# A change to a kernel

A Trainium2 kernel in Tile for eight cores. Each change is traced through the code before it is run; then its result is given, and at the end why.

## The inputs

From the reference program:

~~~python
kernel_name = 'mk_decoder_preln_d1_seqx_r4_81d2ee'
~~~

The reference program's inputs, by name, type and shape, before any split over the cores:

~~~text
x: bfloat16 [4, 512, 512]
ctx_2048: bfloat16 [4, 512, 512]
L0_attn_q_w: bfloat16 [512, 512]
L0_attn_q_b: bfloat16 [512]
L0_attn_k_w: bfloat16 [512, 512]
L0_attn_k_b: bfloat16 [512]
L0_attn_v_w: bfloat16 [512, 512]
L0_attn_v_b: bfloat16 [512]
L0_attn_o_w: bfloat16 [512, 512]
L0_attn_o_b: bfloat16 [512]
L0_ffn_W_up: bfloat16 [512, 512]
L0_ffn_W_down: bfloat16 [512, 512]
L0_ffn_W_gate: bfloat16 [8, 512]
L0_ffn_W_expert: bfloat16 [512, 512]
~~~

## The kernel

This version passes the check below.

~~~python
import numpy as np
import concourse.bass as bass
from concourse import mybir
from concourse.masks import make_identity
from concourse.kernels.custom_comms.operand import get_peer_info
from concourse.libnrt import ArmIdentity
from concourse.replica_groups import get_hbm_peer
BF = mybir.dt.bfloat16
F32 = mybir.dt.float32
AF = mybir.ActivationFunctionType
ALU = mybir.AluOpType
PAIR = ("core_a", "core_b")
SC = 32 ** -0.5
OWN0, OWN1, KA, KB = 0, 1, 2, 3
def input_shard_spec():
    return {"x": (PAIR, None, None), "ctx_2048": (PAIR, None, None)}
def kernel(tc, ins, outs):
    nc = tc.nc
    x, cx, out = ins["x"], ins["ctx_2048"], outs[0]
    W = {k: ins["L0_attn_%s_w" % k] for k in "qkvo"}
    Bi = {k: ins["L0_attn_%s_b" % k] for k in "qkvo"}
    gtab = np.zeros((2, 128, 2), np.float32)
    gtab[0, :, 1] = 1.0
    gtab[1, :, 0] = 1.0
    gate_dram = nc.inline_tensor(gtab, name="gate_table")
    with (
        tc.sbuf_pool(name="sb", bufs=1) as sb,
        tc.sbuf_pool(name="wk", bufs=2) as wk,
        tc.psum_pool(name="ps", bufs=2) as ps,
    ):
        xin = sb.tile([128, 2, 512], BF, name="xin")
        cin = sb.tile([128, 4, 512], BF, name="cin")
        wn = {}
        for k in ("k", "q", "v", "o", "up", "dn", "ex"):
            wn[k] = sb.tile([128, 4, 512], BF, name="wn_" + k)
        wg = sb.tile([8, 512], BF, name="wg")
        qb = sb.tile([128, 4], BF, name="qb")
        kb = sb.tile([128, 4], BF, name="kb")
        vb = sb.tile([128, 512], BF, name="vb")
        ob = sb.tile([1, 512], BF, name="ob")
        gates = sb.tile([128, 2], F32, name="gates")
        zero = sb.tile([128, 512], BF, name="zero")
        nc.vector.memset(zero[:], 0.0)
        ones = sb.tile([1, 128], BF, name="ones")
        nc.vector.memset(ones[:], 1.0)
        def wload(eng, k, src, n=1):
            v = src[:, :].rearrange("(g p) f -> p g f", p=128)
            s = 4 // n
            for i in range(n):
                eng.dma_start(out=wn[k][:, i * s:(i + 1) * s, :], in_=v[:, i * s:(i + 1) * s, :])
        pid0 = nc.sync.partition_id()
        hs = pid0 % 2
        offs = [hs * 128, 384 - hs * 128, 128 - hs * 128, 256 - hs * 256]
        wk_v = W["k"][:, :].rearrange("(g p) f -> p g f", p=128)
        nc.scalar.dma_start(out=wn["k"][:, 0:2, :], in_=wk_v[:, 0:2, :])
        for p in range(2):
            nc.sync.dma_start(out=xin[:, p, :], in_=x[0, bass.ds(offs[p], 128), :])
        nc.scalar.dma_start(out=wn["k"][:, 2:4, :], in_=wk_v[:, 2:4, :])
        wload(nc.sync, "q", W["q"], 2)
        warm = sb.tile([1, 1], F32, name="warm")
        nc.scalar.activation(warm[:], zero[0:1, 0:1], AF.Exp)
        wload(nc.sync, "v", W["v"])
        nc.sync.dma_start(out=kb[:], in_=Bi["k"][:].rearrange("(g p) -> p g", p=128))
        nc.sync.dma_start(out=qb[:], in_=Bi["q"][:].rearrange("(g p) -> p g", p=128))
        nc.sync.dma_start(out=vb[:], in_=Bi["v"][:].partition_broadcast(128))
        nc.sync.dma_start(out=gates[:], in_=gate_dram[bass.ds(hs, 1), :, :].rearrange("a p c -> (a p) c"))
        wload(nc.sync, "o", W["o"])
        nc.sync.dma_start(out=ob[:], in_=Bi["o"][:].rearrange("(a f) -> a f", a=1))
        for p in range(4):
            nc.sync.dma_start(out=cin[:, p, :], in_=cx[0, bass.ds(offs[p], 128), :])
        def late_loads():
            for k in ("up", "dn", "ex"):
                nc.gpsimd.memset(wn[k][0:1, 0, 0:1], 0.0)
            wload(nc.sync, "up", ins["L0_ffn_W_up"])
            wload(nc.sync, "dn", ins["L0_ffn_W_down"])
            wload(nc.sync, "ex", ins["L0_ffn_W_expert"])
            nc.sync.dma_start(out=wg[:], in_=ins["L0_ffn_W_gate"][:, :])
        ident = sb.tile([128, 128], BF, name="ident")
        make_identity(nc, ident[:])
        mb = sb.tile([128, 2, 128], BF, name="mb")
        nc.gpsimd.memset(mb[:], 0.0)
        nc.gpsimd.affine_select(mb[:], mb[:], [[0, 2], [1, 128]], ALU.is_ge, -1e30, base=0, channel_multiplier=-1)
        mhalf = sb.tile([128, 1], F32, name="mhalf")
        nc.gpsimd.memset(mhalf[:], -0.5)
        vaug = sb.tile([128, 2, 16, 33], BF, name="vaug")
        vaugR = sb.tile([128, 2, 16, 33], BF, name="vaugR")
        caug = sb.tile([128, 4, 16, 33], BF, name="caug")
        nc.gpsimd.memset(vaug[:, :, :, 32:33], 1.0)
        nc.gpsimd.memset(caug[:, :, :, 32:33], 1.0)
        vbg = sb.tile([128, 2, 16, 33], BF, name="vbg")
        cag = sb.tile([128, 16, 33], BF, name="cag")
        cbg = sb.tile([128, 16, 33], BF, name="cbg")
        hv = nc.vector.partition_id() % 2
        qsel_off = 128 - hv * 128
        early = sb.tile([1, 1], BF, name="early")
        nc.vector.tensor_copy(early[:], zero[0:1, bass.ds(qsel_off, 1)])
        def stats(parts, st=None):
            mv = wk.tile([128, 2], F32, name="mv", bufs=4)
            if st is None:
                st = wk.tile([128, len(parts), 6], F32, name="st%d" % len(parts), bufs=4)
                for i, s in enumerate(parts):
                    nc.vector.bn_stats(out=st[:, i, :], in_=s)
            nc.vector.bn_aggr(out=mv[:], in_=st[:].rearrange("p a b -> p (a b)"))
            ve = wk.tile([128, 1], F32, name="ve", bufs=4)
            nc.vector.tensor_scalar(ve[:], mv[:, 1:2], 1e-5, None, ALU.add)
            rs = wk.tile([128, 1], F32, name="rs", bufs=4)
            nc.gpsimd.tensor_tensor(rs[:], ve[:], mhalf[:], ALU.pow)
            return mv, rs
        def dummy(dst, n=1):
            for i in range(n):
                nc.tensor.matmul(dst, zero[:, 0:128], zero[:])
        def transpose4(dst, srcs, eng, tag="m", nd=0):
            t = ps.tile([128, 4, 128], BF, name=tag)
            for i, s in enumerate(srcs):
                nc.tensor.transpose(t[:, i, :], s, ident[:])
            if eng == "act":
                nc.scalar.copy(dst, t[:])
            else:
                nc.vector.tensor_copy(dst, t[:])
        def chunks(ap):
            return [ap[:, c * 128:(c + 1) * 128] for c in range(4)]
        wT = {k: sb.tile([128, 4, 512], BF, name="wT_" + k) for k in ("k", "q", "v", "o", "up", "dn")}
        def wtrans(k, g, eng):
            transpose4(wT[k][:, :, g * 128:(g + 1) * 128], chunks(wn[k][:, g, :]), eng)
        def wtrans2(k, a, eng, tag):
            t = ps.tile([128, 2, 4, 128], BF, name=tag)
            for g in range(2):
                for c in range(4):
                    nc.tensor.transpose(t[:, g, c, :], wn[k][:, 2 * a + g, c * 128:(c + 1) * 128], ident[:])
            dst = wT[k][:].rearrange("p c (g o) -> p g c o", g=4)[:, 2 * a:2 * a + 2]
            if eng == "act":
                nc.scalar.copy(dst, t[:])
            else:
                nc.vector.tensor_copy(dst, t[:])
        def trans16(dst, src, engs):
            t = ps.tile([128, 4, 4, 128], BF, name="s")
            for g in range(4):
                for c in range(4):
                    nc.tensor.transpose(t[:, g, c, :], src[:, g, c * 128:(c + 1) * 128], ident[:])
            for a in range(2):
                d = dst.rearrange("p c (g o) -> p g c o", g=4)[:, 2 * a:2 * a + 2]
                if engs[a] == "act":
                    nc.scalar.copy(d, t[:, 2 * a:2 * a + 2])
                else:
                    nc.vector.tensor_copy(d, t[:, 2 * a:2 * a + 2])
        xT = sb.tile([128, 4, 256], BF, name="xT")
        KT = sb.tile([128, 4, 256], BF, name="KT")
        KTR = sb.tile([128, 4, 256], BF, name="KTR")
        KTB = sb.tile([128, 4, 128], BF, name="KTB")
        QT = sb.tile([128, 4, 256], BF, name="QT")
        QS = sb.tile([128, 4, 128], BF, name="QS")
        cT = sb.tile([128, 4, 512], BF, name="cT")
        x2T = sb.tile([128, 4, 256], BF, name="x2T")
        def four(blocks, gp, rp, diag, nd, sel=False, pre=None):
            s = ps.tile([128, 2, 512], F32, name="s")
            dummy(s[:, 0, :], nd)
            if pre:
                pre()
            sv = s[:].rearrange("p i (g t q) -> p i g t q", g=2, t=2)
            for i in range(2):
                if not sel:
                    nc.tensor.matmul(sv[:, i, :, diag, :], ident[:], mb[:], start=True, stop=True)
            for gi in range(2):
                g = 2 * gp + gi
                for t, (K, q) in enumerate(blocks):
                    for i in range(2):
                        rr = slice(32 * (2 * rp + i), 32 * (2 * rp + i) + 32)
                        nc.tensor.matmul(sv[:, i, gi, t, :], K(rr, g), q(rr, g), start=sel, stop=True, skip_group_check=not sel)
            pt = wk.tile([128, 4, 2, 128], BF, name="p1", bufs=8)
            nc.scalar.activation(pt[:], s[:].rearrange("p i (g t q) -> p (i g) t q", g=2, t=2), AF.Exp, scale=SC)
            return pt
        def blk(tile, p):
            return lambda rr, g: tile[rr, g, p * 128:p * 128 + 128]
        def s1(gp, rp, nd=0):
            return four(((blk(KT, 0), blk(QT, 0)), (blk(KTB, 0), blk(QS, 0))), gp, rp, 0, nd)
        def s2(gp, rp, nd=0):
            return four(((blk(KT, 0), blk(QT, 1)), (blk(KT, 1), blk(QT, 1))), gp, rp, 1, nd, True)
        def s3(gp, rp, nd=0, pre=None):
            return four(((blk(cT, 0), blk(x2T, 0)), (blk(cT, KA), blk(x2T, 0))), gp, rp, 0, nd, pre=pre)
        def s5(rp, nd=0):
            s = ps.tile([128, 2, 512], F32, name="s")
            dummy(s[:, 0, :], nd)
            for g in range(4):
                for i in range(2):
                    rr = slice(32 * (2 * rp + i), 32 * (2 * rp + i) + 32)
                    nc.tensor.matmul(s[:, i, g * 128:g * 128 + 128], KTR[rr, g, 0:128], QT[rr, g, 128:256])
            pt = wk.tile([128, 8, 128], BF, name="p5")
            nc.scalar.activation(pt[:], s[:].rearrange("p i (g q) -> p (i g) q", g=4), AF.Exp, scale=SC)
            return pt
        def s4(g, rp, nd=0, pre=None):
            s = ps.tile([128, 2, 512], F32, name="s")
            dummy(s[:, 0, :], nd)
            if pre:
                pre()
            for i in range(2):
                nc.tensor.matmul(s[:, i, 128:256], ident[:], mb[:, 0, :], start=True, stop=True)
            for p in range(4):
                for i in range(2):
                    rr = slice(32 * (2 * rp + i), 32 * (2 * rp + i) + 32)
                    nc.tensor.matmul(s[:, i, p * 128:p * 128 + 128], cT[rr, g, p * 128:p * 128 + 128], x2T[rr, g, 128:256], start=False, stop=True, skip_group_check=True)
            pt = wk.tile([128, 2, 4, 128], BF, name="p4", bufs=8)
            nc.scalar.activation(pt[:].rearrange("p i t q -> p i (t q)"), s[:], AF.Exp, scale=SC)
            return pt
        def pv_mm(h0, nh, terms):
            acc = ps.tile([128, 512], F32, name="pv")
            av = acc[:, 0:nh * 33].rearrange("p (h d) -> p h d", d=33)
            for hi in range(nh):
                lst = terms(h0 + hi)
                for n, (l, rh) in enumerate(lst):
                    nc.tensor.matmul(av[:, hi, :], l, rh, start=n == 0, stop=n == len(lst) - 1)
            rl = wk.tile([128, nh, 1], F32, name="rl%d" % nh, bufs=4)
            nc.vector.reciprocal(rl[:], av[:, :, 32:33])
            return av, rl
        def norm(dst, av, rl):
            nc.vector.tensor_tensor(dst.rearrange("p (h d) -> p h d", d=32), av[:, :, 0:32],
                                    rl[:].to_broadcast([128, rl.shape[1], 32]), ALU.mult)
        def t1of(p1, h):
            g, r = h // 4, h % 4
            return p1[g // 2, r // 2], (r % 2) * 2 + g % 2
        def terms_self(q, p1, p2, p5):
            def f(h):
                g, r = h // 4, h % 4
                t1, idx = t1of(p1, h)
                if q == 0:
                    lst = [(t1[:, idx, 0, :], vaug[:, OWN0, h, :])]
                else:
                    t2, _ = t1of(p2, h)
                    lst = [(t2[:, idx, p, :], vaug[:, p, h, :]) for p in (OWN0, OWN1)]
                    lst.append((p5[r // 2][:, (r % 2) * 4 + g, :], vaugR[:, 0, h, :]))
                lst.append((t1[:, idx, 1, :], vbg[:, q, h, :]))
                return lst
            return f
        def terms_x(q, p3, p4):
            def f(h):
                g, r = h // 4, h % 4
                if q == 0:
                    t, idx = t1of(p3, h)
                    return [(t[:, idx, 0, :], caug[:, OWN0, h, :]), (t[:, idx, 1, :], cag[:, h, :])]
                t = p4[g, r // 2]
                return ([(t[:, r % 2, p, :], caug[:, p, h, :]) for p in (OWN0, OWN1, KA)]
                        + [(t[:, r % 2, KB, :], cbg[:, h, :])])
            return f
        x2 = [sb.tile([128, 512], F32, name="x2_%d" % q) for q in range(2)]
        om = [None, None]
        ctT = [None, None]
        cts = [None, None]
        def self_pv(q, hf, tf):
            if hf == 0:
                cts[q] = wk.tile([128, 512], BF, name="ct")
            av, rl = pv_mm(hf * 8, 8, tf)
            norm(cts[q][:, hf * 256:(hf + 1) * 256], av, rl)
        def self_T(q, nd=0):
            om[q] = ps.tile([128, 512], F32, name="m")
            dummy(om[q][:], nd)
            nc.tensor.matmul(om[q][:], ident[:], xin[:, q, :], start=True, stop=False)
            nc.tensor.matmul(om[q][:], ones[:], ob[:], start=False, stop=False)
            ctT[q] = wk.tile([128, 4, 128], BF, name="ctT")
            transpose4(ctT[q][:], chunks(cts[q][:]), "dve", "pv")
        def self_o(q):
            m = om[q]
            for c in range(4):
                nc.tensor.matmul(m[:], ctT[q][:, c, :], wT["o"][:, c, :], start=False, stop=c == 3)
            om[q] = (m, *stats([m[:]]))
        def self_norm(q):
            m, mv, rs = om[q]
            xn = wk.tile([128, 512], BF, name="xn2")
            nc.vector.tensor_scalar(xn[:], m[:], mv[:, 0:1], rs[:], ALU.subtract, ALU.mult)
            nc.scalar.copy(x2[q][:], m[:])
            return xn
        def self_tail_b(q, xn):
            transpose4(x2T[:, :, q * 128:(q + 1) * 128], chunks(xn[:]), "dve", "pv")
        mine0 = sb.tile([128, 512], BF, name="mine0")
        mine1 = [sb.tile([128, 256], BF, name="mine1%d" % n) for n in range(2)]
        mine = [[mine0[:, 0:256], mine0[:, 256:512]], [m[:] for m in mine1]]
        every0 = sb.tile([128, 8, 512], BF, name="every0")
        every1 = [sb.tile([128, 8, 256], BF, name="every1%d" % n) for n in range(2)]
        x3s = [sb.tile([128, 512], F32, name="x3_%d" % q) for q in range(2)]
        wgT = sb.tile([128, 4, 8], BF, name="wgT")
        x3st = [sb.tile([128, 4, 6], F32, name="x3st_%d" % q) for q in range(2)]
        def x_pv(q, h0, nh, tf):
            sl = slice(h0 * 32, (h0 + nh) * 32)
            ca = wk.tile([128, nh * 32], F32, name="ca%d" % nh, bufs=4)
            av, rl = pv_mm(h0, nh, tf)
            norm(ca[:], av, rl)
            nc.vector.tensor_tensor(x3s[q][:, sl], ca[:], x2[q][:, sl], ALU.add)
            for i in range(h0 // 4, (h0 + nh) // 4):
                nc.vector.bn_stats(out=x3st[q][:, i, :], in_=x3s[q][:, i * 128:(i + 1) * 128])
        def x_center(q):
            mv, rs = stats(None, x3st[q])
            xc = wk.tile([128, 512], BF, name="xc")
            nc.vector.tensor_scalar(xc[:], x3s[q][:], mv[:, 0:1], None, ALU.subtract)
            return xc, rs
        F = [{}, {}]
        def ffn_T(q, xc, rs, nd=0):
            f = F[q]
            f["rs"] = rs
            f["up"] = ps.tile([128, 4, 128], F32, name="m")
            dummy(f["up"][:].rearrange("p a b -> p (a b)"), nd)
            f["nT"] = wk.tile([128, 4, 128], BF, name="nT")
            transpose4(f["nT"][:], chunks(xc[:]), "dve")
        def ffn_lg(q):
            f, rs = F[q], F[q]["rs"]
            lg = ps.tile([128, 8], F32, name="pv")
            for c in range(4):
                nc.tensor.matmul(lg[:], f["nT"][:, c, :], wgT[:, c, :], start=c == 0, stop=c == 3)
            top = wk.tile([128, 8], F32, name="top")
            nc.vector.max(out=top[:], in_=lg[:])
            nm = wk.tile([128, 1], F32, name="nm")
            nc.vector.tensor_scalar(nm[:], top[:, 0:1], rs[:], -1.0, ALU.mult, ALU.mult)
            rw = wk.tile([128, 2], F32, name="rw")
            z = wk.tile([128, 1], F32, name="z")
            nc.scalar.activation(rw[:], top[:, 0:2], AF.Exp, bias=nm[:], scale=rs[:], accum_out=z[:])
            f["rw"], f["z"] = rw, z
        def ffn_lg2(q):
            f, rs, rw, z = F[q], F[q]["rs"], F[q]["rw"], F[q]["z"]
            rz = wk.tile([128, 1], F32, name="rz")
            nc.vector.reciprocal(rz[:], z[:])
            nc.vector.tensor_scalar(rz[:], rz[:], rs[:], None, ALU.mult)
            rn = wk.tile([128, 2], F32, name="rn")
            f["sw"] = wk.tile([128, 1], F32, name="sw")
            nc.vector.tensor_scalar(rn[:], rw[:], rz[:], 0.0, ALU.mult, ALU.add, accum_out=f["sw"][:])
        def ffn_up(q, o0, o1):
            f = F[q]
            for o in range(o0, o1):
                for c in range(4):
                    nc.tensor.matmul(f["up"][:, o, :], wT["up"][:, c, o * 128:(o + 1) * 128], f["nT"][:, c, :], start=c == 0, stop=c == 3)
            if o1 == 4:
                f["hT"] = wk.tile([128, 4, 128], BF, name="hT")
                if q == 0:
                    nc.vector.tensor_scalar(f["hT"][:], f["up"][:], 0.0, None, ALU.max)
                else:
                    nc.scalar.activation(f["hT"][:], f["up"][:], AF.Relu)
        def ffn_ex(q):
            f = F[q]
            ex = ps.tile([128, 512], F32, name="pv")
            for c in range(4):
                nc.tensor.matmul(ex[:], f["nT"][:, c, :], wn["ex"][:, c, :], start=c == 0, stop=c == 3)
            f["t1"] = wk.tile([128, 512], F32, name="t1")
            nc.vector.scalar_tensor_tensor(f["t1"][:], ex[:], f["sw"][:], x3s[q][:], ALU.mult, ALU.add)
        def ffn_dn(q):
            f = F[q]
            for n in range(2):
                sl = slice(n * 256, (n + 1) * 256)
                dn = ps.tile([128, 256], F32, name="m")
                for c in range(4):
                    nc.tensor.matmul(dn[:], f["hT"][:, c, :], wT["dn"][:, c, sl], start=c == 0, stop=c == 3)
                nc.vector.scalar_tensor_tensor(mine[q][n], dn[:], f["rs"][:], f["t1"][:, sl], ALU.mult, ALU.add)
        def kmm(g):
            mk = ps.tile([128, 256], F32, name="pv")
            for c in range(4):
                nc.tensor.matmul(mk[:], wT["k"][:, c, g * 128:(g + 1) * 128], xT[:, c, :], start=c == 0, stop=c == 3)
            nc.scalar.activation(KT[:, g, :], mk[:], AF.Identity, bias=kb[:, g:g + 1])
        def qmm(g):
            mq = ps.tile([128, 256], F32, name="m")
            for c in range(4):
                nc.tensor.matmul(mq[:], wT["q"][:, c, g * 128:(g + 1) * 128], xT[:, c, :], start=c == 0, stop=c == 3)
            nc.vector.tensor_scalar(QT[:, g, :], mq[:], qb[:, g:g + 1], None, ALU.add)
            nc.vector.tensor_copy(QS[:, g, :], QT[:, g, bass.ds(qsel_off, 128)])
        def vmm(p):
            m = ps.tile([128, 512], F32, name=("pv", "m")[p % 2])
            for c in range(4):
                nc.tensor.matmul(m[:], xT[:, c, p * 128:(p + 1) * 128], wT["v"][:, c, :], start=c == 0, stop=c == 3)
            nc.vector.tensor_tensor(
                vaug[:, p, :, 0:32], m[:].rearrange("p (h d) -> p h d", d=32),
                vb[:].rearrange("p (h d) -> p h d", d=32), ALU.add)
        def ctx_cast(p):
            nc.gpsimd.tensor_copy(caug[:, p, :, 0:32], cin[:, p, :].rearrange("p (h d) -> p h d", d=32))
        def ctx(p, eng):
            transpose4(cT[:, :, p * 128:(p + 1) * 128], chunks(cin[:, p, :]), eng)
        ov = out[:, :, :].rearrange("b (t p) f -> p b t f", p=128)
        bufs = [(mine0, every0), (mine1[0], every1[0]), (mine1[1], every1[1])]
        with tc.collective(replica_groups=[list(range(8))], shared_outs=[b[:] for _, b in bufs] + [KTR[:], vaugR[:]], sems=5) as cc:
            place = {}
            for k in range(128):
                place[ArmIdentity(k, n=128).logical] = ArmIdentity(k, n=128).pa
            def swap(dst, src, n):
                for arm in tc.SwitchCoreId([mybir.EngineType.Pool], n=128):
                    to = get_hbm_peer(arm.pa)
                    cc.remote_dma(dst, src, remote_sem=cc.sems[n], pid=to.peer_pid,
                                  routing_id=to.peer_routing_id, dma_engine_mask=to.peer_dma_mask)
                return 16
            def send(*ns):
                for arm in tc.SwitchCoreId([mybir.EngineType.Pool], n=128):
                    rank = arm.logical % 8
                    to = get_peer_info(arm.pa, place[arm.logical - rank])
                    for n in ns:
                        m, e = bufs[n]
                        cc.remote_dma(e[:, rank, :], m[:], remote_sem=cc.sems[n], pid=to.peer_pid,
                                      routing_id=to.peer_routing_id, dma_engine_mask=to.peer_dma_mask)
            def recv_store(n):
                e = bufs[n][1]
                for arm in tc.SwitchCoreId([mybir.EngineType.Pool], n=128):
                    base = arm.logical - arm.logical % 8
                    if arm.logical == base:
                        inc = sum(bin(get_peer_info(place[base + r], arm.pa).peer_dma_mask).count("1") for r in range(8))
                        cc.wait_inc(cc.sems[n], inc, acquire=[e[:]])
                with tc.If(pid0 == 0):
                    ev = e[:].rearrange("p (b h) f -> p b h f", h=2)
                    for h in range(2):
                        t = 3 - h if n else h
                        dst = ov[:, :, t, (n - 1) * 256:n * 256] if n else ov[:, :, t, :]
                        nc.sync.dma_start(out=dst, in_=ev[:, :, h, :])
            with tc.manual_schedule(engines={mybir.EngineType.PE, mybir.EngineType.Pool, mybir.EngineType.DVE, mybir.EngineType.Activation}):
                wz = ps.tile([128, 512], F32, name="pv")
                for i in range(5):
                    nc.tensor.matmul(wz[:], zero[:, 0:128], zero[:])
                def select(pt):
                    nc.gpsimd.affine_select(pt[:, :, 1, :], pt[:, :, 1, :], [[0, 4], [1, 128]], ALU.is_ge, 0.0, base=0, channel_multiplier=-1)
                p1, p2, p3, p4 = {}, {}, {}, {}
                wtrans2("k", 0, "act", "m")
                wtrans2("k", 1, "act", "pv")
                wtrans2("q", 0, "act", "m")
                wtrans2("q", 1, "act", "pv")
                sts, mvs, ves, rss, xns = [], [], [], [], []
                for p in range(2):
                    st = wk.tile([128, 6], F32, name="st")
                    nc.vector.bn_stats(out=st[:], in_=xin[:, p, :])
                    sts.append(st)
                for p in range(2):
                    mv = wk.tile([128, 2], F32, name="mvx")
                    nc.vector.bn_aggr(out=mv[:], in_=sts[p][:])
                    mvs.append(mv)
                for p in range(2):
                    ve = wk.tile([128, 1], F32, name="vex")
                    nc.vector.tensor_scalar(ve[:], mvs[p][:, 1:2], 1e-5, None, ALU.add)
                    rs = wk.tile([128, 1], F32, name="rsx")
                    nc.gpsimd.tensor_tensor(rs[:], ve[:], mhalf[:], ALU.pow)
                    rss.append(rs)
                for p in range(2):
                    xn = wk.tile([128, 512], BF, name="xn")
                    nc.vector.tensor_scalar(xn[:], xin[:, p, :], mvs[p][:, 0:1], rss[p][:], ALU.subtract, ALU.mult)
                    xns.append(xn)
                for p in range(2):
                    transpose4(xT[:, :, p * 128:(p + 1) * 128], chunks(xns[p][:]), "dve", "s")
                for g in range(4):
                    kmm(g)
                swap(KTR[:].rearrange("p g t -> p (g t)"), KT[:].rearrange("p g t -> p (g t)"), 3)
                cc.wait_inc(cc.sems[3], 16, acquire=[KTR[:]])
                for g in range(4):
                    qmm(g)
                p2[0, 0] = s2(0, 0)
                p2[0, 1] = s2(0, 1)
                ctx_cast(0)
                wtrans2("v", 0, "dve", "pv")
                wtrans2("v", 1, "dve", "m")
                select(p2[0, 0])
                p2[1, 0] = s2(1, 0)
                vmm(0)
                ctx_cast(1)
                select(p2[0, 1])
                p2[1, 1] = s2(1, 1)
                vmm(1)
                nc.vector.tensor_copy(KTB[:], KTR[:, :, bass.ds(qsel_off, 128)])
                swap(vaugR[:].rearrange("p t h d -> p (t h d)"), vaug[:].rearrange("p t h d -> p (t h d)"), 4)
                late_loads()
                select(p2[1, 0])
                ctx_cast(2)
                p1[0, 0] = s1(0, 0)
                select(p2[1, 1])
                ctx_cast(3)
                cc.wait_inc(cc.sems[4], 16, acquire=[vaugR[:]])
                wtrans("o", 0, "dve")
                p1[0, 1] = s1(0, 1)
                wtrans("o", 1, "dve")
                for j in range(2):
                    nc.vector.tensor_scalar(vbg[:, j], vaugR[:, bass.ds(1 - hv, 1)].rearrange("p a h d -> p (a h) d"), gates[:, j:j + 1], None, ALU.mult)
                p1[1, 0] = s1(1, 0)
                wtrans("o", 2, "dve")
                p1[1, 1] = s1(1, 1)
                wtrans("o", 3, "dve")
                nc.gpsimd.tensor_scalar(cag[:], caug[:, KA], gates[:, 0:1], None, ALU.mult)
                nc.gpsimd.tensor_scalar(cbg[:], caug[:, KB], gates[:, 1:2], None, ALU.mult)
                tf = terms_self(0, p1, p2, None)
                self_pv(0, 0, tf)
                p5 = [s5(0)]
                self_pv(0, 1, tf)
                p5.append(s5(1))
                trans16(cT[:], cin[:], ("act", "act"))
                self_T(0)
                self_o(0)
                tf = terms_self(1, p1, p2, p5)
                self_pv(1, 0, tf)
                self_pv(1, 1, tf)
                trans16(wT["up"][:], wn["up"][:], ("act", "act"))
                xn0 = self_norm(0)
                self_T(1)
                trans16(wT["dn"][:], wn["dn"][:], ("act", "act"))
                gm = ps.tile([128, 4, 8], BF, name="pv")
                for c in range(4):
                    nc.tensor.transpose(gm[:, c, :], wg[:, c * 128:(c + 1) * 128], ident[0:8, 0:8])
                nc.vector.tensor_copy(wgT[:], gm[:])
                self_tail_b(0, xn0)
                self_o(1)
                p3[0, 0] = s3(0, 0)
                p3[0, 1] = s3(0, 1)
                p3[1, 0] = s3(1, 0, 2)
                p3[1, 1] = s3(1, 1, 2)
                xn1 = self_norm(1)
                p4[0, 0] = s4(0, 0, 2, lambda: self_tail_b(1, xn1))
                tf = terms_x(0, p3, p4)
                p4[0, 1] = s4(0, 1, 1)
                x_pv(0, 0, 8, tf)
                p4[1, 0] = s4(1, 0, 1)
                x_pv(0, 8, 8, tf)
                xc, rs0 = x_center(0)
                p4[1, 1] = s4(1, 1, 2)
                p4[2, 0] = s4(2, 0, 1)
                ffn_T(0, xc, rs0)
                ffn_lg(0)
                ffn_up(0, 0, 2)
                p4[2, 1] = s4(2, 1)
                ffn_up(0, 2, 4)
                ffn_lg2(0)
                tf = terms_x(1, p3, p4)
                p4[3, 0] = s4(3, 0)
                ffn_ex(0)
                p4[3, 1] = s4(3, 1)
                x_pv(1, 0, 8, tf)
                ffn_dn(0)
                send(0)
                x_pv(1, 8, 4, tf)
                x_pv(1, 12, 4, tf)
                xc, rs1 = x_center(1)
                recv_store(0)
                ffn_T(1, xc, rs1, 8)
                ffn_lg(1)
                ffn_up(1, 0, 4)
                ffn_lg2(1)
                ffn_ex(1)
                ffn_dn(1)
                send(1, 2)
                recv_store(1)
                recv_store(2)
~~~

## The check

Each version is built for the chip and then run in the instruction-level simulator with its race detector on. The run must end, and the outputs must be finite and agree with the reference within bounds. A version can fail by a data race, a semaphore race, a deadlock, NaN or inf, wrong values, a read of memory that it has not written, or a refusal by the build. The simulator fills memory that was never written with NaN and refuses most reads of bytes that still belong to an earlier tile. Tile gives a tile its slot at its first write; tiles of one tag take their slots in the order in which the code first writes them, while other ready work may be reordered; a deadlock over slots is found when the kernel is built. The race detector takes semaphore waits and drains, with what follows from them, as order. Queue order serves between TensorE's matmuls and transposes, except in the row-tile case below; on another engine it does not order a compute instruction's write after an earlier compute instruction's read, whatever the distance. It also counts as data races, when nothing orders them, two engines on one PSUM bank and 32-partition quadrant, reads included; two matmuls from different row tiles of one tiling mode into one bank and quadrant; and two Pool instructions in which different Q7 cores both read or both write the same 16 partitions, the cores being counted from each operand's start partition. A wait on an engine's compute instruction covers its earlier compute instructions. Most reads of SBUF or PSUM bytes last written under another tensor's name are refused, padding included.

## Change 1, to the kernel above

~~~diff
--- before.py
+++ after.py
@@ -55,7 +55,7 @@
         nc.scalar.dma_start(out=wn["k"][:, 0:2, :], in_=wk_v[:, 0:2, :])
         for p in range(2):
             nc.sync.dma_start(out=xin[:, p, :], in_=x[0, bass.ds(offs[p], 128), :])
-        nc.scalar.dma_start(out=wn["k"][:, 2:4, :], in_=wk_v[:, 2:4, :])
+        nc.sync.dma_start(out=wn["k"][:, 2:4, :], in_=wk_v[:, 2:4, :])
         wload(nc.sync, "q", W["q"], 2)
         warm = sb.tile([1, 1], F32, name="warm")
         nc.scalar.activation(warm[:], zero[0:1, 0:1], AF.Exp)
@@ -64,23 +64,26 @@
         nc.sync.dma_start(out=qb[:], in_=Bi["q"][:].rearrange("(g p) -> p g", p=128))
         nc.sync.dma_start(out=vb[:], in_=Bi["v"][:].partition_broadcast(128))
         nc.sync.dma_start(out=gates[:], in_=gate_dram[bass.ds(hs, 1), :, :].rearrange("a p c -> (a p) c"))
-        wload(nc.sync, "o", W["o"])
         nc.sync.dma_start(out=ob[:], in_=Bi["o"][:].rearrange("(a f) -> a f", a=1))
-        for p in range(4):
-            nc.sync.dma_start(out=cin[:, p, :], in_=cx[0, bass.ds(offs[p], 128), :])
+        nc.sync.dma_start(out=wg[:], in_=ins["L0_ffn_W_gate"][:, :])
+        def mid_loads():
+            nc.gpsimd.memset(wn["o"][0:1, 0, 0:1], 0.0)
+            nc.gpsimd.memset(cin[0:1, :, 0:1], 0.0)
+            wload(nc.sync, "o", W["o"])
+            for p in range(4):
+                nc.sync.dma_start(out=cin[:, p, :], in_=cx[0, bass.ds(offs[p], 128), :])
         def late_loads():
             for k in ("up", "dn", "ex"):
                 nc.gpsimd.memset(wn[k][0:1, 0, 0:1], 0.0)
             wload(nc.sync, "up", ins["L0_ffn_W_up"])
             wload(nc.sync, "dn", ins["L0_ffn_W_down"])
             wload(nc.sync, "ex", ins["L0_ffn_W_expert"])
-            nc.sync.dma_start(out=wg[:], in_=ins["L0_ffn_W_gate"][:, :])
         ident = sb.tile([128, 128], BF, name="ident")
         make_identity(nc, ident[:])
         mb = sb.tile([128, 2, 128], BF, name="mb")
         nc.gpsimd.memset(mb[:], 0.0)
         nc.gpsimd.affine_select(mb[:], mb[:], [[0, 2], [1, 128]], ALU.is_ge, -1e30, base=0, channel_multiplier=-1)
-        mhalf = sb.tile([128, 1], F32, name="mhalf")
+        mhalf = sb.tile([128, 2], F32, name="mhalf")
         nc.gpsimd.memset(mhalf[:], -0.5)
         vaug = sb.tile([128, 2, 16, 33], BF, name="vaug")
         vaugR = sb.tile([128, 2, 16, 33], BF, name="vaugR")
@@ -104,7 +107,7 @@
             ve = wk.tile([128, 1], F32, name="ve", bufs=4)
             nc.vector.tensor_scalar(ve[:], mv[:, 1:2], 1e-5, None, ALU.add)
             rs = wk.tile([128, 1], F32, name="rs", bufs=4)
-            nc.gpsimd.tensor_tensor(rs[:], ve[:], mhalf[:], ALU.pow)
+            nc.gpsimd.tensor_tensor(rs[:], ve[:], mhalf[:, 0:1], ALU.pow)
             return mv, rs
         def dummy(dst, n=1):
             for i in range(n):
@@ -171,8 +174,8 @@
             return pt
         def blk(tile, p):
             return lambda rr, g: tile[rr, g, p * 128:p * 128 + 128]
-        def s1(gp, rp, nd=0):
-            return four(((blk(KT, 0), blk(QT, 0)), (blk(KTB, 0), blk(QS, 0))), gp, rp, 0, nd)
+        def s1(gp, rp, sel):
+            return four(((blk(KT, 0), blk(QT, 0)), (blk(KTB, 0), blk(QS, 0))), gp, rp, 0, 0, sel)
         def s2(gp, rp, nd=0):
             return four(((blk(KT, 0), blk(QT, 1)), (blk(KT, 1), blk(QT, 1))), gp, rp, 1, nd, True)
         def s3(gp, rp, nd=0, pre=None):
@@ -252,10 +255,10 @@
         def self_T(q, nd=0):
             om[q] = ps.tile([128, 512], F32, name="m")
             dummy(om[q][:], nd)
+            ctT[q] = wk.tile([128, 4, 128], BF, name="ctT")
+            transpose4(ctT[q][:], chunks(cts[q][:]), "dve", "pv")
             nc.tensor.matmul(om[q][:], ident[:], xin[:, q, :], start=True, stop=False)
             nc.tensor.matmul(om[q][:], ones[:], ob[:], start=False, stop=False)
-            ctT[q] = wk.tile([128, 4, 128], BF, name="ctT")
-            transpose4(ctT[q][:], chunks(cts[q][:]), "dve", "pv")
         def self_o(q):
             m = om[q]
             for c in range(4):
@@ -286,9 +289,14 @@
             for i in range(h0 // 4, (h0 + nh) // 4):
                 nc.vector.bn_stats(out=x3st[q][:, i, :], in_=x3s[q][:, i * 128:(i + 1) * 128])
         def x_center(q):
-            mv, rs = stats(None, x3st[q])
+            mv = wk.tile([128, 2], F32, name="mv", bufs=4)
+            nc.vector.bn_aggr(out=mv[:], in_=x3st[q][:].rearrange("p a b -> p (a b)"))
             xc = wk.tile([128, 512], BF, name="xc")
             nc.vector.tensor_scalar(xc[:], x3s[q][:], mv[:, 0:1], None, ALU.subtract)
+            ve = wk.tile([128, 1], F32, name="ve", bufs=4)
+            nc.vector.tensor_scalar(ve[:], mv[:, 1:2], 1e-5, None, ALU.add)
+            rs = wk.tile([128, 1], F32, name="rs", bufs=4)
+            nc.gpsimd.tensor_tensor(rs[:], ve[:], mhalf[:, 0:1], ALU.pow)
             return xc, rs
         F = [{}, {}]
         def ffn_T(q, xc, rs, nd=0):
@@ -337,14 +345,16 @@
                 nc.tensor.matmul(ex[:], f["nT"][:, c, :], wn["ex"][:, c, :], start=c == 0, stop=c == 3)
             f["t1"] = wk.tile([128, 512], F32, name="t1")
             nc.vector.scalar_tensor_tensor(f["t1"][:], ex[:], f["sw"][:], x3s[q][:], ALU.mult, ALU.add)
-        def ffn_dn(q):
+        def ffn_dn(q, n):
             f = F[q]
-            for n in range(2):
-                sl = slice(n * 256, (n + 1) * 256)
-                dn = ps.tile([128, 256], F32, name="m")
-                for c in range(4):
-                    nc.tensor.matmul(dn[:], f["hT"][:, c, :], wT["dn"][:, c, sl], start=c == 0, stop=c == 3)
-                nc.vector.scalar_tensor_tensor(mine[q][n], dn[:], f["rs"][:], f["t1"][:, sl], ALU.mult, ALU.add)
+            sl = slice(n * 256, (n + 1) * 256)
+            f["dn", n] = dn = ps.tile([128, 256], F32, name="m")
+            for c in range(4):
+                nc.tensor.matmul(dn[:], f["hT"][:, c, :], wT["dn"][:, c, sl], start=c == 0, stop=c == 3)
+        def ffn_out(q, n):
+            f = F[q]
+            sl = slice(n * 256, (n + 1) * 256)
+            nc.vector.scalar_tensor_tensor(mine[q][n], f["dn", n][:], f["rs"][:], f["t1"][:, sl], ALU.mult, ALU.add)
         def kmm(g):
             mk = ps.tile([128, 256], F32, name="pv")
             for c in range(4):
@@ -354,8 +364,10 @@
             mq = ps.tile([128, 256], F32, name="m")
             for c in range(4):
                 nc.tensor.matmul(mq[:], wT["q"][:, c, g * 128:(g + 1) * 128], xT[:, c, :], start=c == 0, stop=c == 3)
-            nc.vector.tensor_scalar(QT[:, g, :], mq[:], qb[:, g:g + 1], None, ALU.add)
-            nc.vector.tensor_copy(QS[:, g, :], QT[:, g, bass.ds(qsel_off, 128)])
+            if g == 1:
+                nc.scalar.activation(QT[:, g, :], mq[:], AF.Identity, bias=qb[:, g:g + 1])
+            else:
+                nc.vector.tensor_scalar(QT[:, g, :], mq[:], qb[:, g:g + 1], None, ALU.add)
         def vmm(p):
             m = ps.tile([128, 512], F32, name=("pv", "m")[p % 2])
             for c in range(4):
@@ -404,130 +416,137 @@
                 wz = ps.tile([128, 512], F32, name="pv")
                 for i in range(5):
                     nc.tensor.matmul(wz[:], zero[:, 0:128], zero[:])
-                def select(pt):
-                    nc.gpsimd.affine_select(pt[:, :, 1, :], pt[:, :, 1, :], [[0, 4], [1, 128]], ALU.is_ge, 0.0, base=0, channel_multiplier=-1)
+                def select(pt, t):
+                    nc.gpsimd.affine_select(pt[:, :, t, :], pt[:, :, t, :], [[0, 4], [1, 128]], ALU.is_ge, 0.0, base=0, channel_multiplier=-1)
                 p1, p2, p3, p4 = {}, {}, {}, {}
                 wtrans2("k", 0, "act", "m")
                 wtrans2("k", 1, "act", "pv")
                 wtrans2("q", 0, "act", "m")
                 wtrans2("q", 1, "act", "pv")
-                sts, mvs, ves, rss, xns = [], [], [], [], []
+                st = wk.tile([128, 2, 6], F32, name="stx")
+                mv = wk.tile([128, 2, 2], F32, name="mvx")
                 for p in range(2):
-                    st = wk.tile([128, 6], F32, name="st")
-                    nc.vector.bn_stats(out=st[:], in_=xin[:, p, :])
-                    sts.append(st)
+                    nc.vector.bn_stats(out=st[:, p, :], in_=xin[:, p, :])
                 for p in range(2):
-                    mv = wk.tile([128, 2], F32, name="mvx")
-                    nc.vector.bn_aggr(out=mv[:], in_=sts[p][:])
-                    mvs.append(mv)
-                for p in range(2):
-                    ve = wk.tile([128, 1], F32, name="vex")
-                    nc.vector.tensor_scalar(ve[:], mvs[p][:, 1:2], 1e-5, None, ALU.add)
-                    rs = wk.tile([128, 1], F32, name="rsx")
-                    nc.gpsimd.tensor_tensor(rs[:], ve[:], mhalf[:], ALU.pow)
-                    rss.append(rs)
+                    nc.vector.bn_aggr(out=mv[:, p, :], in_=st[:, p, :])
+                ve = wk.tile([128, 2], F32, name="vex")
+                nc.vector.tensor_scalar(ve[:], mv[:, :, 1], 1e-5, None, ALU.add)
+                rs = wk.tile([128, 2], F32, name="rsx")
+                nc.gpsimd.tensor_tensor(rs[:], ve[:], mhalf[:], ALU.pow)
+                xns = []
                 for p in range(2):
                     xn = wk.tile([128, 512], BF, name="xn")
-                    nc.vector.tensor_scalar(xn[:], xin[:, p, :], mvs[p][:, 0:1], rss[p][:], ALU.subtract, ALU.mult)
+                    nc.vector.tensor_scalar(xn[:], xin[:, p, :], mv[:, p, 0:1], rs[:, p:p + 1], ALU.subtract, ALU.mult)
                     xns.append(xn)
                 for p in range(2):
                     transpose4(xT[:, :, p * 128:(p + 1) * 128], chunks(xns[p][:]), "dve", "s")
                 for g in range(4):
                     kmm(g)
                 swap(KTR[:].rearrange("p g t -> p (g t)"), KT[:].rearrange("p g t -> p (g t)"), 3)
+                mid_loads()
                 cc.wait_inc(cc.sems[3], 16, acquire=[KTR[:]])
-                for g in range(4):
-                    qmm(g)
+                qmm(0)
+                qmm(1)
                 p2[0, 0] = s2(0, 0)
                 p2[0, 1] = s2(0, 1)
+                qmm(2)
+                qmm(3)
+                nc.vector.tensor_copy(QS[:], QT[:, :, bass.ds(qsel_off, 128)])
+                select(p2[0, 0], 1)
+                select(p2[0, 1], 1)
+                wtrans2("v", 0, "dve", "pv")
+                p2[1, 0] = s2(1, 0)
+                wtrans2("v", 1, "dve", "m")
+                nc.vector.tensor_copy(KTB[:], KTR[:, :, bass.ds(qsel_off, 128)])
+                select(p2[1, 0], 1)
+                p2[1, 1] = s2(1, 1)
+                vmm(0)
+                p1[0, 0] = s1(0, 0, True)
+                vmm(1)
+                select(p2[1, 1], 1)
                 ctx_cast(0)
-                wtrans2("v", 0, "dve", "pv")
-                wtrans2("v", 1, "dve", "m")
-                select(p2[0, 0])
-                p2[1, 0] = s2(1, 0)
-                vmm(0)
-                ctx_cast(1)
-                select(p2[0, 1])
-                p2[1, 1] = s2(1, 1)
-                vmm(1)
-                nc.vector.tensor_copy(KTB[:], KTR[:, :, bass.ds(qsel_off, 128)])
                 swap(vaugR[:].rearrange("p t h d -> p (t h d)"), vaug[:].rearrange("p t h d -> p (t h d)"), 4)
                 late_loads()
-                select(p2[1, 0])
-                ctx_cast(2)
-                p1[0, 0] = s1(0, 0)
-                select(p2[1, 1])
-                ctx_cast(3)
+                p1[0, 1] = s1(0, 1, True)
+                select(p1[0, 0], 0)
                 cc.wait_inc(cc.sems[4], 16, acquire=[vaugR[:]])
+                select(p1[0, 1], 0)
                 wtrans("o", 0, "dve")
-                p1[0, 1] = s1(0, 1)
+                p1[1, 0] = s1(1, 0, True)
                 wtrans("o", 1, "dve")
                 for j in range(2):
                     nc.vector.tensor_scalar(vbg[:, j], vaugR[:, bass.ds(1 - hv, 1)].rearrange("p a h d -> p (a h) d"), gates[:, j:j + 1], None, ALU.mult)
-                p1[1, 0] = s1(1, 0)
-                wtrans("o", 2, "dve")
-                p1[1, 1] = s1(1, 1)
-                wtrans("o", 3, "dve")
-                nc.gpsimd.tensor_scalar(cag[:], caug[:, KA], gates[:, 0:1], None, ALU.mult)
-                nc.gpsimd.tensor_scalar(cbg[:], caug[:, KB], gates[:, 1:2], None, ALU.mult)
+                p1[1, 1] = s1(1, 1, False)
+                select(p1[1, 0], 0)
                 tf = terms_self(0, p1, p2, None)
                 self_pv(0, 0, tf)
+                wtrans("o", 2, "dve")
                 p5 = [s5(0)]
+                wtrans("o", 3, "dve")
                 self_pv(0, 1, tf)
                 p5.append(s5(1))
-                trans16(cT[:], cin[:], ("act", "act"))
+                for p in range(1, 4):
+                    ctx_cast(p)
+                nc.gpsimd.tensor_scalar(cag[:], caug[:, KA], gates[:, 0:1], None, ALU.mult)
                 self_T(0)
                 self_o(0)
+                nc.gpsimd.tensor_scalar(cbg[:], caug[:, KB], gates[:, 1:2], None, ALU.mult)
+                trans16(cT[:], cin[:], ("act", "act"))
                 tf = terms_self(1, p1, p2, p5)
                 self_pv(1, 0, tf)
+                xn0 = self_norm(0)
                 self_pv(1, 1, tf)
+                self_tail_b(0, xn0)
                 trans16(wT["up"][:], wn["up"][:], ("act", "act"))
-                xn0 = self_norm(0)
                 self_T(1)
-                trans16(wT["dn"][:], wn["dn"][:], ("act", "act"))
+                p3[0, 0] = s3(0, 0)
+                self_o(1)
+                p3[0, 1] = s3(0, 1)
+                p3[1, 0] = s3(1, 0, 2)
+                xn1 = self_norm(1)
+                self_tail_b(1, xn1)
+                p3[1, 1] = s3(1, 1)
+                p4[0, 0] = s4(0, 0)
+                trans16(wT["dn"][:], wn["dn"][:], ("dve", "act"))
                 gm = ps.tile([128, 4, 8], BF, name="pv")
                 for c in range(4):
                     nc.tensor.transpose(gm[:, c, :], wg[:, c * 128:(c + 1) * 128], ident[0:8, 0:8])
                 nc.vector.tensor_copy(wgT[:], gm[:])
-                self_tail_b(0, xn0)
-                self_o(1)
-                p3[0, 0] = s3(0, 0)
-                p3[0, 1] = s3(0, 1)
-                p3[1, 0] = s3(1, 0, 2)
-                p3[1, 1] = s3(1, 1, 2)
-                xn1 = self_norm(1)
-                p4[0, 0] = s4(0, 0, 2, lambda: self_tail_b(1, xn1))
                 tf = terms_x(0, p3, p4)
-                p4[0, 1] = s4(0, 1, 1)
+                p4[0, 1] = s4(0, 1)
                 x_pv(0, 0, 8, tf)
-                p4[1, 0] = s4(1, 0, 1)
+                p4[1, 0] = s4(1, 0)
                 x_pv(0, 8, 8, tf)
                 xc, rs0 = x_center(0)
                 p4[1, 1] = s4(1, 1, 2)
-                p4[2, 0] = s4(2, 0, 1)
+                p4[2, 0] = s4(2, 0, 2)
+                p4[2, 1] = s4(2, 1, 2)
                 ffn_T(0, xc, rs0)
                 ffn_lg(0)
-                ffn_up(0, 0, 2)
-                p4[2, 1] = s4(2, 1)
-                ffn_up(0, 2, 4)
+                ffn_up(0, 0, 4)
+                p4[3, 0] = s4(3, 0)
                 ffn_lg2(0)
                 tf = terms_x(1, p3, p4)
-                p4[3, 0] = s4(3, 0)
+                x_pv(1, 0, 8, tf)
+                p4[3, 1] = s4(3, 1)
+                x_pv(1, 8, 4, tf)
                 ffn_ex(0)
-                p4[3, 1] = s4(3, 1)
-                x_pv(1, 0, 8, tf)
-                ffn_dn(0)
-                send(0)
-                x_pv(1, 8, 4, tf)
                 x_pv(1, 12, 4, tf)
                 xc, rs1 = x_center(1)
-                recv_store(0)
-                ffn_T(1, xc, rs1, 8)
+                ffn_dn(0, 0)
+                ffn_dn(0, 1)
+                ffn_out(0, 0)
+                ffn_T(1, xc, rs1, 3)
+                ffn_out(0, 1)
                 ffn_lg(1)
+                send(0)
                 ffn_up(1, 0, 4)
                 ffn_lg2(1)
                 ffn_ex(1)
-                ffn_dn(1)
+                for n in range(2):
+                    ffn_dn(1, n)
+                    ffn_out(1, n)
+                recv_store(0)
                 send(1, 2)
                 recv_store(1)
                 recv_store(2)
~~~

### Trace

1. The diff, in order.
 - `wn["k"][:, 2:4, :]` moves from the scalar DMA queue to the sync queue.
 - The `o` and `cin` loads move into `mid_loads`, which first does two Pool memsets (`wn["o"][0:1, 0, 0:1]`, `cin[0:1, :, 0:1]`). `wg` is loaded early.
 - `mhalf` becomes [128, 2], and `stats` reads column 0.
 - `s1` takes `sel`, so its mask is either a matmul or a later `select(pt, 0)`.
 - `self_T` does its transposes (tag `pv`) before the two `om` matmuls (tag `m`).
 - `x_center` is written out, with `ve` and `rs` after `xc`.
 - `ffn_dn(q)` is split into `ffn_dn(q, n)` (PE, tag `m`) and `ffn_out(q, n)` (DVE, reads that tile).
 - `qmm(1)` evacuates on ACT, and `QS` is copied once for all groups.
 - The x statistics use joint tiles `stx`, `mvx`, `vex`, `rsx`.
 - The body is reordered, and the tail is interleaved with `ffn_T(1, xc, rs1, 3)`.

2. DMA and `mid_loads`. Does anything read `wn["o"]`, `cin` or `wg` before it is loaded? `mid_loads()` is called after the `kmm` group. The first readers in code are `ctx_cast(0)` for `cin` and `wtrans("o", 0, "dve")` for `o`, both later. `wg` is loaded before the body and read by the `gm` transposes. The memset bytes are overwritten by the following DMA, which Tile orders as write after write. Closed.

3. Statistics. `mv[:, :, 1]` is a [128, 2] view with step 2, and `ve`, `rs` and `mhalf` are all [128, 2]. All operands of the Pool `pow` are F32 in SBUF, which GpSimd can reach. `rs[:, p:p + 1]` is a per-partition scalar. `st[:, p, :]` is written for p = 0 and 1 before `bn_aggr` reads each. In `x_center`, `x3st[q]` has its four slices filled by the 8+8 or 8+4+4 `x_pv` calls that come first. Closed.

4. `s1` with `sel=True`. Is the causal mask kept? The scores skip the mask matmul and use `start=True`. Each matmul fills its own 128 columns once, so clearing the bank's bits loses no sum: the Trainium skill's PSUM page says a first matmul clears bits, not data. The `i` index picks the bank as well as the row tile, so the row tiles of one call stay in separate banks. `pt` is viewed (4, 2, 128), and `select(p1[..], 0)` zeroes the diagonal block t = 0 for `p1[0,0]`, `p1[0,1]` and `p1[1,0]`. `p1[1, 1] = s1(1, 1, False)` takes the additive mask. Four blocks are masked once each, before `self_pv(0, 0, tf)`. Closed.

5. `qmm` and `QS`. `s2(0, ·)` needs g = 0 and 1, from `qmm(0)` and `qmm(1)`. `s2(1, ·)` comes after `qmm(2)` and `qmm(3)`. `QS[:]` is copied after all four and first read by `s1(0, 0, True)`. `KTB` is copied after the wait on `cc.sems[3]` and before that read. Closed.

6. PSUM slots in the self-attention part. Tag `m` has two slots (`bufs=2`). In `self_T(0)` with nd = 0, `om[0]` is first written at the identity matmul and ends with `self_norm(0)`. `self_T(1)` takes the second slot for `om[1]`, freed by `self_norm(1)`. The transposes in between use `pv` or `s`. Each `pv` tile is read on DVE (or ACT in `kmm`) right after its matmuls, with no later `pv` tile required first. Closed.

7. `s` slots. `trans16(wT["dn"][:], wn["dn"][:], ("dve", "act"))` has one half evacuated by each engine. The halves `2a:2a+2` are 2 × 4 × 128 × 2 bytes = 2048 bytes, one bank each, so DVE and ACT read different banks. Its DVE copy depends only on PE work that precedes it. Closed.

8. `m` slots in the tail, with the code order written out:
 - `ffn_T(0, …)`: the transpose tile `t0` takes a slot; with nd = 0 the dummies write nothing, so `up0` takes its slot only at its first write, in `ffn_up(0, 0, 4)`. `t0` is freed by its `nc.vector.tensor_copy`. `up0` is freed by `f["hT"]` in `ffn_up(0, 0, 4)`, on DVE since q = 0.
 - `ffn_dn(0, 0)`: `dn00` takes a slot, say A.
 - `ffn_dn(0, 1)`: `dn01` takes slot B.
 - `ffn_out(0, 0)`: DVE reads `dn00`, so A becomes free.
 - `ffn_T(1, xc, rs1, 3)`: `up1` is first written by `dummy(..., 3)` and takes A. Then `transpose4(f["nT"][:], chunks(xc[:]), "dve")` makes `t1` with the default tag `m`.
 - `ffn_out(0, 1)`: only here does DVE read `dn01`.

9. Which slot can `t1` have? A holds `up1`, whose last reader is the `hT` activation in `ffn_up(1, 0, 4)`. That needs `f["nT"]`, which is copied from `t1`, so A cannot become free first. B holds `dn01`, whose only reader is `ffn_out(0, 1)`. So the PE transposes into `t1` wait for `ffn_out(0, 1)`.

10. Can `ffn_out(0, 1)` run before those transposes? It is a `nc.vector.scalar_tensor_tensor`. On DVE the code puts `nc.vector.tensor_copy(dst, t[:])` of `t1` ahead of it, and that copy waits for the transposes. The body is inside `tc.manual_schedule(engines={… PE, Pool, DVE, Activation})`, which names DVE, so its instructions stay in the written order. ScalarE and VectorE queues are strict FIFO by the Trainium skill's tensor-engine page, so the chip would not swap them either. The cycle is: transposes of `t1` → slot B → `ffn_out(0, 1)` → DVE copy of `t1` → transposes of `t1`.

11. Could something break the cycle? Three `m` tiles (`dn01`, `up1`, `t1`) are wanted alive at once. `ps` is made with `bufs=2`, and no `m` tile call overrides it. Nor is there spare PSUM in other tags: `m` 2 banks, `pv` 2, and `s` 2 × 2 = 4 make all 8, and tags do not lend slots. First write, not the `tile()` call, gives the slot, but the dummies write `up1` before `t1`, and `dn01` is written before both. In the old text `ffn_dn(0)` had both DVE reads inside it, so `dn01` was already read before `ffn_T(1, …)`. If the DVE order were not held, the scheduler could lift `ffn_out(0, 1)`. The named engine set speaks against that.

12. The rest of the tail. `send(0)` follows both `ffn_out(0, ·)`, so `mine0` is complete. For q = 1 each `ffn_dn(1, n)` is followed by its `ffn_out(1, n)`. `recv_store(0)` before `send(1, 2)` waits on all cores' first sends, which do not depend on the second. No further fault appears.

13. Weighing: the masks, statistics and loads close. The slot cycle on tag `m` at `ffn_T(1, xc, rs1, 3)` does not depend on timing or data. It should be met when the kernel is built, before any simulation. The forecast is a deadlock.

Verdict before the run: it deadlocks (chance of passing: 6 in 100).

### Result

The version deadlocked.

~~~text
concourse.bass_interp.DeadlockException: Deadlock detected!
Tile m_1393 (needed by I-1394, InstMatmult from kernel.py::118) is waiting for a slot of tag 'm' (without tag= or offset=, a tile's tag is its name) of pool 'ps' (bufs=2); all of that tag's slots are held by m_1382, m_1388.
If the tiles on a line above must be live at the same time, raise bufs= for their tag or give some of them another tag.
Core 0, ins I-1395, InstMatmult from kernel.py::118 deadlocked waiting for instruction I-1394, InstMatmult from kernel.py::118 to start in instruction I-1395
Core 0, ins I-1396, InstMatmult from kernel.py::118 deadlocked waiting for instruction I-1394, InstMatmult from kernel.py::118 to start in instruction I-1396
Core 0, ins I-1398, InstTensorCopy from kernel.py::122 deadlocked waiting for instruction I-1395, InstMatmult from kernel.py::118 to complete in instruction I-1398
Core 0, ins I-1398, InstTensorCopy from kernel.py::122 deadlocked waiting for instruction I-1397, InstMatmult from kernel.py::118 to complete in instruction I-1398
Core 0, ins I-1398, InstTensorCopy from kernel.py::122 deadlocked waiting for instruction I-1396, InstMatmult 
~~~

## Trying a fix

Steps 8 to 11 found this fault. m_1393 is `t1`, first written by transpose I-1394. Counting names, m_1382 is `dn01` and m_1388 is `up1`; I-1398 is the DVE copy of `t1`. The repair must place `ffn_out(0, 1)`, `dn01`'s only reader, ahead of that copy.

~~~diff
--- before.py
+++ after.py
@@ -537,6 +537,6 @@
                 ffn_dn(0, 1)
                 ffn_out(0, 0)
+                ffn_out(0, 1)
                 ffn_T(1, xc, rs1, 3)
-                ffn_out(0, 1)
                 ffn_lg(1)
                 send(0)
~~~

Both readers of the `dn` tiles now stand before `ffn_T(1, xc, rs1, 3)`, so `up1` and `t1` can take the two `m` slots. `ffn_out(0, 1)` needs only `rs0`, `f["t1"]` and finished matmuls, all written earlier. No tile or byte is added, and the split of `ffn_dn` stays. The remaining risk is a race or wrong value elsewhere in the reordered body, which the deadlock hid; the recount of the `pv`, `s` and `p1` slots shows none. Chance of passing: 88 in 100.

The patched version passed the check.

The run bears out the cause: with the two lines swapped, no `m` tile waits for a slot whose last reader is held behind that tile's own copy, and the whole check passes; the patched version was not run on a chip. The patch cures the fault and keeps the split of `ffn_dn`. It gives up placing `ffn_out(0, 1)` behind the copy of `t1`. "The repair must place" is too strong: by the code, the tag `"pv"` for `t1` in `ffn_T` would break the cycle too.

## Why change 1 failed

The deciding rule is the code's own: `ps` has `bufs=2` with no more for tag `m`, and `tc.manual_schedule` holds DVE to its written order. The deadlock bears out the second. In the original kernel `ffn_dn(0)` issued both DVE reads before `ffn_T(1, xc, rs1, 8)`, so no `dn` tile was still waiting for a read there.

On a chip. The build stops while the instructions are being ordered, so no program exists and nothing reaches a chip.

The trace in hindsight. Steps 8 to 10 decided it. The doubt left in step 11, whether DVE could lift `ffn_out(0, 1)`, is settled: it was not lifted, and the patched version passes once the code itself writes it first.

Step 6 is false where it says "Each `pv` tile is read on DVE (or ACT in `kmm`)": `wtrans2("k", 1, "act", "pv")` and `wtrans2("q", 1, "act", "pv")` are read on ACT too, and `wz` is not read in the printed code. Step 4 is loose where it says that `select(p1[..], 0)` "zeroes the diagonal block": it zeroes only the entries whose key comes after the query and keeps the rest. Step 12 is false where "`recv_store(0)` before `send(1, 2)` waits": `cc.wait_inc` by default executes nothing, and later accesses to `e` wait for the count.

To carry over. When a consumer is split from its producer and moved past other work, count per tag, in SBUF or PSUM, the tiles still waiting for their last read at each new first write. Where they fill the tag's `bufs`, follow those reads along their engines' written order, where the schedule holds it: one of them must be able to run without the new tile.
